# Reordering the attention pipeline step (last layer) on the tensor, scalar and vector engines

A Trainium2 kernel in raw Bass, reviewed for correctness before it was run.

## The reference

~~~python
import numpy as np
import jax
import jax.numpy as jnp
def _softmax(x, axis=-1):
    return jax.nn.softmax(x, axis=axis)
def _gelu(x):
    return jax.nn.gelu(x, approximate=True)
def _silu(x):
    return jax.nn.silu(x)
def _sigmoid(x):
    return jax.nn.sigmoid(x)
def _layernorm(x, axis=-1, eps=1e-05):
    m = jnp.mean(x, axis=axis, keepdims=True)
    v = jnp.var(x, axis=axis, keepdims=True)
    return (x - m) / jnp.sqrt(v + eps)
def _scatter_add(tgt, idx, src, axis=0):
    return tgt.at[idx].add(src)
def _segment_sum(src, seg, n):
    return jax.ops.segment_sum(src, seg, n)
kernel_name = 'mk_adj_preln_d4_adj_r2_29eb0b'
def setup_inputs(seed: int=0):
    np.random.seed(seed)
    _w = jnp.asarray
    def _rec_inputs():
        import jax
        import jax.numpy as jnp
        _gk = jax.random.key(seed)
        x = -0.000125 + 0.9999 * jax.random.normal(jax.random.fold_in(_gk, 1), (16, 512, 128), jnp.float32)
        _w = (1.0 + jnp.arange(512, dtype=jnp.float32)) ** (-0.5)
        _w = _w / _w.mean()
        _pij = jnp.clip(0.015625 * _w[:, None] * _w[None, :], 0.0, 1.0)
        _a = jax.random.uniform(jax.random.fold_in(_gk, 2), (512, 512)) < _pij
        _a = jnp.logical_or(_a, jnp.swapaxes(_a, -1, -2))
        _a = jnp.logical_or(_a, jnp.eye(512, dtype=bool))
        _af = _a.astype(jnp.float32)
        _af = _af * jax.random.uniform(jax.random.fold_in(_gk, 3), (512, 512), jnp.float32, 0.05, 0.000488281)
        adj = _af
        return (x, adj)
    x, adj = _rec_inputs()
    def _L0_gnn_setup():
        import jax, jax.numpy as jnp
        import numpy as np
        B, T, D, H = (64, 1024, 128, 128)
        MAX_SKIP = 4
        def _lstm_last(Wih, Whh, bih, bhh, xs):
            N, _, Hd = xs.shape
            bias = bih + bhh
            def step(carry, x_t):
                h, c = carry
                g = x_t @ Wih.T + h @ Whh.T + bias
                i, f, gg, o = jnp.split(g, 4, axis=-1)
                c = jax.nn.sigmoid(f) * c + jax.nn.sigmoid(i) * jnp.tanh(gg)
                h = jax.nn.sigmoid(o) * jnp.tanh(c)
                return ((h, c), None)
            init = (jnp.zeros((N, Hd), xs.dtype), jnp.zeros((N, Hd), xs.dtype))
            (h_last, _), _ = jax.lax.scan(step, init, jnp.swapaxes(xs, 0, 1))
            return h_last
        key = jax.random.key(seed)
        ks = jax.random.split(key, 8)
        s = 0.05
        x = jax.random.normal(ks[0], (B, T, D), jnp.float32)
        adj = jax.random.uniform(ks[1], (T, T), jnp.float32) / T
        Wg0 = jax.random.normal(ks[2], (D, H), jnp.float32) * s
        bg0 = jnp.zeros((H,), jnp.float32)
        Wg1 = jax.random.normal(ks[3], (H, H), jnp.float32) * s
        bg1 = jnp.zeros((H,), jnp.float32)
        Wih = jax.random.normal(ks[4], (MAX_SKIP, 4 * H, H), jnp.float32) * s
        Whh = jax.random.normal(ks[5], (MAX_SKIP, 4 * H, H), jnp.float32) * s
        bih = jax.random.normal(ks[6], (MAX_SKIP, 4 * H), jnp.float32) * s
        bhh = jax.random.normal(ks[7], (MAX_SKIP, 4 * H), jnp.float32) * s
        return dict(x=x, adj=adj, Wg0=Wg0, bg0=bg0, Wg1=Wg1, bg1=bg1, Wih=Wih, Whh=Whh, bih=bih, bhh=bhh)
    _L0_gnn_all = _L0_gnn_setup()
    _L0_gnn_in = {k: v for k, v in _L0_gnn_all.items() if k in ('Wg0', 'bg0', 'Wg1', 'bg1', 'Wih', 'Whh', 'bih', 'bhh')}
    del _L0_gnn_all
    def _L1_gnn_setup():
        import jax, jax.numpy as jnp
        import numpy as np
        ALPHA = 0.2
        key = jax.random.key(seed)
        k1, k2, k3, k4 = jax.random.split(key, 4)
        B, N, Fin, Fout = (8, 1024, 128, 128)
        h = jax.random.normal(k1, (B, N, Fin), dtype=jnp.float32)
        adj = jax.random.randint(k2, (N, N), 0, 2).astype(jnp.float32)
        adj = jnp.maximum(adj, jnp.eye(N, dtype=jnp.float32))
        def xavier(k, shape, gain=1.414):
            fan_in, fan_out = (shape[0], shape[1])
            a = gain * np.sqrt(6.0 / (fan_in + fan_out))
            return jax.random.uniform(k, shape, dtype=jnp.float32, minval=-a, maxval=a)
        W = xavier(k3, (Fin, Fout))
        a = xavier(k4, (2 * Fout, 1))
        return {'h': h, 'adj_matrix': adj, 'W': W, 'a': a}
    _L1_gnn_all = _L1_gnn_setup()
    _L1_gnn_in = {k: v for k, v in _L1_gnn_all.items() if k in ('W', 'a')}
    del _L1_gnn_all
    def _L2_gnn_setup():
        import jax, jax.numpy as jnp
        import numpy as np
        EPS = 1e-05
        def _batchnorm(x, gamma, beta):
            mu = jnp.mean(x, axis=0)
            var = jnp.var(x, axis=0)
            return (x - mu) * jax.lax.rsqrt(var + EPS) * gamma + beta
        key = jax.random.key(seed)
        ks = jax.random.split(key, 4)
        b, n, d, h, o = (32, 1024, 128, 256, 128)
        features = jax.random.normal(ks[0], (b, n, d), dtype=jnp.float32)
        A = jax.random.uniform(ks[1], (n, n), dtype=jnp.float32)
        lim1 = float(np.sqrt(6.0 / (d + h)))
        W1 = jax.random.uniform(ks[2], (h, d), minval=-lim1, maxval=lim1, dtype=jnp.float32)
        b1 = jnp.zeros((h,), jnp.float32)
        lim2 = float(np.sqrt(6.0 / (h + o)))
        W2 = jax.random.uniform(ks[3], (o, h), minval=-lim2, maxval=lim2, dtype=jnp.float32)
        b2 = jnp.zeros((o,), jnp.float32)
        g1 = jnp.ones((h,), jnp.float32)
        be1 = jnp.zeros((h,), jnp.float32)
        g2 = jnp.ones((o,), jnp.float32)
        be2 = jnp.zeros((o,), jnp.float32)
        return {'features': features, 'A': A, 'W1': W1, 'b1': b1, 'g1': g1, 'be1': be1, 'W2': W2, 'b2': b2, 'g2': g2, 'be2': be2}
    _L2_gnn_all = _L2_gnn_setup()
    _L2_gnn_in = {k: v for k, v in _L2_gnn_all.items() if k in ('W1', 'b1', 'g1', 'be1', 'W2', 'b2', 'g2', 'be2')}
    del _L2_gnn_all
    def _L3_gnn_setup():
        import jax, jax.numpy as jnp
        import numpy as np
        NEG = -1e+30
        key = jax.random.key(seed)
        ks = jax.random.split(key, 4)
        B, T, C = (4, 2048, 128)
        x = jax.random.normal(ks[0], (B, T, C), dtype=jnp.float32)
        adj_mask = jax.random.normal(ks[1], (T, T), dtype=jnp.float32)
        Wqkv = jax.random.normal(ks[2], (C, 3 * C), dtype=jnp.float32) * (1.0 / np.sqrt(C))
        Wo = jax.random.normal(ks[3], (C, C), dtype=jnp.float32) * (1.0 / np.sqrt(C))
        return {'x': x, 'adj_mask': adj_mask, 'Wqkv': Wqkv, 'Wo': Wo}
    _L3_gnn_all = _L3_gnn_setup()
    _L3_gnn_in = {k: v for k, v in _L3_gnn_all.items() if k in ('Wqkv', 'Wo')}
    del _L3_gnn_all
    return {'x': x, 'adj': adj, 'L0_gnn_Wg0': _L0_gnn_in['Wg0'], 'L0_gnn_bg0': _L0_gnn_in['bg0'], 'L0_gnn_Wg1': _L0_gnn_in['Wg1'], 'L0_gnn_bg1': _L0_gnn_in['bg1'], 'L0_gnn_Wih': _L0_gnn_in['Wih'], 'L0_gnn_Whh': _L0_gnn_in['Whh'], 'L0_gnn_bih': _L0_gnn_in['bih'], 'L0_gnn_bhh': _L0_gnn_in['bhh'], 'L1_gnn_W': _L1_gnn_in['W'], 'L1_gnn_a': _L1_gnn_in['a'], 'L2_gnn_W1': _L2_gnn_in['W1'], 'L2_gnn_b1': _L2_gnn_in['b1'], 'L2_gnn_g1': _L2_gnn_in['g1'], 'L2_gnn_be1': _L2_gnn_in['be1'], 'L2_gnn_W2': _L2_gnn_in['W2'], 'L2_gnn_b2': _L2_gnn_in['b2'], 'L2_gnn_g2': _L2_gnn_in['g2'], 'L2_gnn_be2': _L2_gnn_in['be2'], 'L3_gnn_Wqkv': _L3_gnn_in['Wqkv'], 'L3_gnn_Wo': _L3_gnn_in['Wo']}
def reference(x, adj, L0_gnn_Wg0, L0_gnn_bg0, L0_gnn_Wg1, L0_gnn_bg1, L0_gnn_Wih, L0_gnn_Whh, L0_gnn_bih, L0_gnn_bhh, L1_gnn_W, L1_gnn_a, L2_gnn_W1, L2_gnn_b1, L2_gnn_g1, L2_gnn_be1, L2_gnn_W2, L2_gnn_b2, L2_gnn_g2, L2_gnn_be2, L3_gnn_Wqkv, L3_gnn_Wo):
    import jax
    import jax.numpy as jnp
    def _L0_gnn_ref(x, adj, Wg0, bg0, Wg1, bg1, Wih, Whh, bih, bhh):
        import jax, jax.numpy as jnp
        import numpy as np
        B, T, D, H = (64, 1024, 128, 128)
        MAX_SKIP = 4
        def _lstm_last(Wih, Whh, bih, bhh, xs):
            N, _, Hd = xs.shape
            bias = bih + bhh
            def step(carry, x_t):
                h, c = carry
                g = x_t @ Wih.T + h @ Whh.T + bias
                i, f, gg, o = jnp.split(g, 4, axis=-1)
                c = jax.nn.sigmoid(f) * c + jax.nn.sigmoid(i) * jnp.tanh(gg)
                h = jax.nn.sigmoid(o) * jnp.tanh(c)
                return ((h, c), None)
            init = (jnp.zeros((N, Hd), xs.dtype), jnp.zeros((N, Hd), xs.dtype))
            (h_last, _), _ = jax.lax.scan(step, init, jnp.swapaxes(xs, 0, 1))
            return h_last
        h = jax.nn.relu(jnp.einsum('ts,bsh->bth', adj, x @ Wg0 + bg0))
        h = jax.nn.relu(jnp.einsum('ts,bsh->bth', adj, h @ Wg1 + bg1))
        Bv, Tv, Hd = h.shape
        for p in range(1, MAX_SKIP + 1):
            nw = Tv // p
            wins = h[:, :nw * p, :].reshape(Bv * nw, p, Hd)
            last = _lstm_last(Wih[p - 1], Whh[p - 1], bih[p - 1], bhh[p - 1], wins)
            idx = jnp.arange(nw) * p + (p - 1)
            h = h.at[:, idx, :].set(last.reshape(Bv, nw, Hd))
        return h
    def _L1_gnn_ref(h, adj_matrix, W, a):
        import jax, jax.numpy as jnp
        import numpy as np
        ALPHA = 0.2
        Fout = W.shape[1]
        Wh = jnp.einsum('bnf,fo->bno', h, W)
        a1, a2 = (a[:Fout, 0], a[Fout:, 0])
        s1 = Wh @ a1
        s2 = Wh @ a2
        e = s1[:, :, None] + s2[:, None, :]
        e = jnp.where(e >= 0, e, ALPHA * e)
        e = jnp.where(adj_matrix[None] == 0, -jnp.inf, e)
        attention = jax.nn.softmax(e, axis=-1)
        h_prime = jnp.einsum('bij,bjo->bio', attention, Wh)
        return h_prime
    def _L2_gnn_ref(features, A, W1, b1, g1, be1, W2, b2, g2, be2):
        import jax, jax.numpy as jnp
        import numpy as np
        EPS = 1e-05
        def _batchnorm(x, gamma, beta):
            mu = jnp.mean(x, axis=0)
            var = jnp.var(x, axis=0)
            return (x - mu) * jax.lax.rsqrt(var + EPS) * gamma + beta
        b, n, d = features.shape
        A_norm = A + jnp.eye(n, dtype=A.dtype)
        deg = jnp.sum(A_norm, axis=0) + jnp.sum(A_norm, axis=1) - jnp.diagonal(A_norm)
        dinv = jax.lax.rsqrt(deg)
        A_hat = A_norm * dinv[:, None] * dinv[None, :]
        agg = jnp.einsum('nm,bmd->bnd', A_hat, features)
        x = agg.reshape(-1, d)
        h = jax.nn.relu(_batchnorm(x @ W1.T + b1, g1, be1))
        out = h @ W2.T + b2
        out = _batchnorm(out, g2, be2)
        return out.reshape(b, n, -1)
    def _L3_gnn_ref(x, adj_mask, Wqkv, Wo):
        import jax, jax.numpy as jnp
        import numpy as np
        NEG = -1e+30
        B, T, C = x.shape
        qkv = x @ Wqkv
        q, k, v = jnp.split(qkv, 3, axis=-1)
        scale = 1.0 / jnp.sqrt(jnp.asarray(C, dtype=x.dtype))
        scores = jnp.einsum('btd,bsd->bts', q, k) * scale + adj_mask
        causal = jnp.tril(jnp.ones((T, T), dtype=bool))
        scores = jnp.where(causal, scores, NEG)
        attn = jax.nn.softmax(scores, axis=-1)
        y = jnp.einsum('bts,bsd->btd', attn, v)
        return y @ Wo
    h = jnp.maximum(_layernorm(x, axis=-1), 0.0)
    x = x + _L0_gnn_ref(h, adj, L0_gnn_Wg0, L0_gnn_bg0, L0_gnn_Wg1, L0_gnn_bg1, L0_gnn_Wih, L0_gnn_Whh, L0_gnn_bih, L0_gnn_bhh)
    h = jnp.maximum(_layernorm(x, axis=-1), 0.0)
    x = x + _L1_gnn_ref(h, adj, L1_gnn_W, L1_gnn_a)
    h = jnp.maximum(_layernorm(x, axis=-1), 0.0)
    x = x + _L2_gnn_ref(h, adj, L2_gnn_W1, L2_gnn_b1, L2_gnn_g1, L2_gnn_be1, L2_gnn_W2, L2_gnn_b2, L2_gnn_g2, L2_gnn_be2)
    h = jnp.maximum(_layernorm(x, axis=-1), 0.0)
    x = x + _L3_gnn_ref(h, adj, L3_gnn_Wqkv, L3_gnn_Wo)
    return x
_drawn_inputs = setup_inputs
def setup_inputs(seed=0):
    import zlib
    import numpy as np
    out = dict(_drawn_inputs(seed))
    spreads = {'L0_gnn_bg0': (0.0, 0.8),
     'L0_gnn_bg1': (0.0, 0.8),
     'L2_gnn_b1': (0.0, 0.8),
     'L2_gnn_g1': (1.0, 0.2),
     'L2_gnn_be1': (0.0, 0.1),
     'L2_gnn_b2': (0.0, 0.8),
     'L2_gnn_g2': (1.0, 0.2),
     'L2_gnn_be2': (0.0, 0.1)}
    factors = {'L0_gnn_Wg0': 7.939, 'L0_gnn_Wg1': 5.536, 'L0_gnn_Wih': 3.55, 'L0_gnn_Whh': 8.0}
    for name, (base, spread) in spreads.items():
        noise = np.random.default_rng([zlib.crc32(name.encode()), seed]).standard_normal(out[name].shape)
        drawn = base * np.exp(spread * noise) if base else spread * noise
        out[name] = jnp.asarray(drawn.astype(out[name].dtype))
    for name, factor in factors.items():
        out[name] = (out[name] * factor).astype(out[name].dtype)
    return out
~~~

## The kernel before

This version passed the check below.

Parts that the change does not touch are left out, as marked.

~~~python
from contextlib import ExitStack
import concourse.bass as bass
from concourse import mybir
F32 = mybir.dt.float32
F32R = mybir.dt.float32r
ALU = mybir.AluOpType
ACT = mybir.ActivationFunctionType
P = 128
NB, T, D = 16, 512, 128
CH = T // P
SKIP = 4
HALVES = 2
EPS = 1e-5
NEG = -1e30
SLOPE = 0.2
VECS = [("bih", 16), ("bg0", 1), ("b1", 2), ("g1", 2), ("be1", 2), ("b2", 1), ("g2", 1), ("be2", 1), ("a", 2)]
COL, _at = {}, 0
for _name, _n in VECS:
    COL[_name] = _at
    _at += _n
NVEC = _at
BHH_COL = 32
# ... lines 23 to 43 left out
def program(nc, x, adj, Wg0, bg0, Wg1, bg1, Wih, Whh, bih, bhh, gat_W, gat_a,
            W1, b1, g1, be1, W2, b2, g2, be2, Wqkv, Wo, out):
    ctx = ExitStack()
    with ctx:
        def sb(name, shape, dt=F32):
            return ctx.enter_context(nc.sbuf_tensor(name, shape, dt))
        def sem(name):
            return ctx.enter_context(nc.semaphore(name))
        bank = [ctx.enter_context(nc.psum_tensor(f"bank{i}", [P, 512], F32)) for i in range(8)]
        X = sb("x_stream", [P, NB, CH, D])
        A = sb("adj_rows", [P, CH, T])
# ... lines 55 to 62 left out
        V = sb("vec_cols", [P, 48])
# ... lines 64 to 72 left out
        w_qk = sb("w_qk", [P, P])
        w_vo = sb("w_vo", [P, P])
        bg1_all = sb("bg1_all", [P, P])
        deg = sb("deg", [P, CH])
# ... lines 77 to 103 left out
        SR = sb("scratch_r", [P, 8192], F32R)
        SF = sb("scratch_f", [P, 9728])
# ... lines 106 to 125 left out
        N = carve(SF, 0, 4, CH, D)
# ... lines 127 to 143 left out
        TG = carve(SF, 0, 2, 4, T)
        CC = carve(SF, 4096, 2, T)
        TC = carve(SF, 5120, 2, T)
        HF = carve(SF, 6144, 2, T)
        TA = carve(SF, 7168, T)
        TB = carve(SF, 7680, T)
        HT = carve(SF, 2048, T)
        AG = carve(SF, 2560, T)
        U = carve(SF, 3072, 2, CH, T)
        PT = carve(SF, 7168, CH, T)
        NT = carve(SF, 9216, T)
        OS = carve(SF, 9216, T)
# ... lines 156 to 158 left out
        RZ = carve(SF, 2048, 2, HALVES, T)
# ... lines 160 to 257 left out
        GATES = (0, 2, 1, 3)
# ... lines 259 to 266 left out
        def lstm_walk(p, emit):
            R_ = lstm_units(p)[2]
# ... lines 269 to 277 left out
        def lstm_loop(eng, body):
            for p in range(1, SKIP + 1):
                R_ = lstm_units(p)[2]
# ... lines 281 to 286 left out
        GROUPS = [("adj", 0), ("adj", 1), ("adj", 2), ("adj", 3), ("vec", 0), ("bg1", 0), ("rowsum", 0),
# ... lines 288 to 290 left out
        BANKS = [3, 4, 5, 6, 7, 7, 7] + [7] * 7 + [0, 1, 2, 3, 4, 5, 6] + [4, 5, 6, 7]
        BEFORE_GCN, FIRST_STEPS, AFTER = range(0, 4), {2: range(4, 7)}, {
            NB: range(7, 8), NB + 1: range(8, 9), NB + 2: range(9, 11), NB + 3: range(11, 13), NB + 4: range(13, 14)}
        WITH_GCN = {**FIRST_STEPS, **AFTER}
        LSTM_WEIGHTS = range(14, 21)
        A_HAT = range(21, 25)
# ... lines 297 to 383 left out
        def _(pe):
# ... lines 385 to 509 left out
            def back_to_rows(st, s):
# ... lines 511 to 514 left out
                transposes4(0, [HT[:, c * P:(c + 1) * P] for c in range(CH)]).then_inc(s["t1"], 1)
            def rows_to_col(st, s, nth):
                b, r = st.b(1), st.ring(1, 4)
                pe.wait_ge(ln_normed, nth * NB + b + 1)
                if st.from_(1, 1):
                    pe.wait_ge(s["nt"], b)
                transposes4(1, [N[:, r, c, :] for c in range(CH)]).then_inc(s["t2"], 1)
            def attend(st, s):
                b, r = st.b(4), st.ring(4, 4)
                pe.wait_ge(s["pt_act"], 2 * b + 2)
# ... lines 525 to 530 left out
                mm.then_inc(s["ag_mm"], 1)
            def project_out(st, s, w):
                pe.wait_ge(s["ag"], st.b(4) + 1)
                for c in range(CH):
                    mm = pe.matmul(bank[7][:, c * P:(c + 1) * P], AG[:, c * P:(c + 1) * P], w, start=True, stop=True)
                mm.then_inc(s["out_mm"], 1)
            def probs_t(st, s, c, bk):
                b = st.b(3)
                pe.wait_ge(s["exp"], 4 * b + c + 1)
# ... lines 540 to 546 left out
            def gat_step(st):
# ... lines 548 to 551 left out
                if st.has(1):
                    rows_to_col(st, gat, 1)
                if st.has(4):
                    attend(st, gat)
                if st.has(3):
                    probs_t(st, gat, 0, 4)
                if st.has(4):
                    project_out(st, gat, gat_w[:, :])
                if st.has(3):
                    probs_t(st, gat, 1, 4)
                if st.has(1):
                    b, r = st.b(1), st.ring(1, 2)
                    pe.wait_ge(gat["nt"], b + 1)
                    if st.from_(1, 2):
                        pe.wait_ge(gat["u"], 4 * b - 4)
                    pe.matmul(bank[2 + r][:, :], gat_v2[:, :], NT, start=True, stop=True)
                    if st.has(0):
                        pe.wait_ge(gat["x_new"], b + 2)
                    for c in range(CH):
                        mm = pe.matmul(bank[0][:, c:c + 1], NT[:, c * P:(c + 1) * P], gat_v[:, 0:1],
                                       start=True, stop=True)
                    mm.then_inc(gat["proj"], 1)
                if st.has(3):
                    probs_t(st, gat, 2, 4)
                    probs_t(st, gat, 3, 4)
            pe.wait_ge(all_gates, SUB[SKIP + 1])
            pipeline(pe, 8, 4, 4, gat_step, lambda j: prepare(A_HAT if j == 0 else ()))
            def l2_step(st):
                if st.has(2):
                    b, r = st.b(2), st.ring(2, 2)
                    pe.wait_ge(l2_split, b + 1)
                    if st.from_(2, 2):
                        pe.wait_ge(l2_agg_split, b - 1)
                    for c in range(CH):
                        mm = product(pe, bank[r][:, :], (Nh[:, r, c, :], Nl[:, r, c, :]), (Ath[:, c, :], Atl[:, c, :]),
                                     c == 0, c == CH - 1)
                    mm.then_inc(l2_agg, 1)
                if st.has(3):
                    b, r = st.b(3), st.ring(3, 2)
                    pe.wait_ge(l2_agg_split, b + 1)
                    if st.from_(3, 2):
                        pe.wait_ge(l2_zstats, b - 1)
                    for h in range(HALVES):
                        mm = product(pe, bank[2 + 2 * r + h][:, :], (bn_wh[:, h, :], bn_wl[:, h, :]),
                                     (colb(Ch, b), colb(Cl, b)))
                    mm.then_inc(l2_z, 1)
            pe.wait_ge(gat["final"], NB)
            pipeline(pe, 6, 2, 3, l2_step)
            def l2b_step(st):
                if st.has(0):
                    b, r = st.b(0), st.ring(0, 2)
                    if st.from_(0, 2):
                        pe.wait_ge(l2_relu, b - 1)
                    for h in range(HALVES):
                        mm = product(pe, bank[2 * r + h][:, :], (bn_wh[:, h, :], bn_wl[:, h, :]),
                                     (colb(Ch, b), colb(Cl, b)))
                    mm.then_inc(l2_z2, 1)
                if st.has(1):
                    b, r = st.b(1), st.ring(1, 2)
                    pe.wait_ge(l2_r_split, b + 1)
                    if st.from_(1, 2):
                        pe.wait_ge(l2_o_split, b - 1)
                    for h in range(HALVES):
                        mm = product(pe, bank[4 + r][:, :], (bn_wh[:, 2 + h, :], bn_wl[:, 2 + h, :]),
                                     (Rh[:, r, h, :], Rl[:, r, h, :]), h == 0, h == HALVES - 1)
                    mm.then_inc(l2_o, 1)
            pe.wait_ge(l2_zstats, NB)
            pipeline(pe, 4, 2, 1, l2b_step)
            def att_step(st):
                def scores(c):
                    b, r = st.b(2), st.ring(2, 2)
                    w = (c + 1) * P
                    if c >= 2 or st.from_(2, 1):
                        pe.wait_ge(att["u"], 4 * b + c - 1)
                    q = slice(c * P, w)
                    product(pe, bank[3 + c % 2][:, 0:w], (QTh[:, r, q], QTl[:, r, q]),
                            (NTh[:, r, 0:w], NTl[:, r, 0:w])).then_inc(att["sc"], 1)
                if st.has(0):
                    back_to_rows(st, att)
                if st.has(1):
                    rows_to_col(st, att, 3)
                if st.has(4):
                    attend(st, att)
                if st.has(2):
                    pe.wait_ge(att["qt"], st.b(2) + 1)
                    scores(0)
                    scores(1)
                if st.has(3):
                    probs_t(st, att, 0, 5)
                if st.has(1):
                    b, r = st.b(1), st.ring(1, 2)
                    pe.wait_ge(att["nt"], b + 1)
                    if st.from_(1, 1):
                        pe.wait_ge(att["qt"], b)
                    product(pe, bank[2][:, :], (w_qkh, w_qkl), (NTh[:, r, :], NTl[:, r, :])).then_inc(att["proj"], 1)
                if st.has(2):
                    scores(2)
                if st.has(3):
                    probs_t(st, att, 1, 5)
                if st.has(4):
                    project_out(st, att, w_vo[:, :])
                if st.has(2):
                    scores(3)
                if st.has(3):
                    probs_t(st, att, 2, 5)
                    probs_t(st, att, 3, 5)
            pe.wait_ge(att["w_split"], 1)
            pe.wait_ge(l2_o_split, NB)
            pipeline(pe, 8, 4, 4, att_step)
        @block.scalar
        def _(act):
            act.wait_ge(consts, 6)
            act.activation(s1x[:, 0:1], ones[:, 0:1], ACT.Tanh)
            act.activation(ones_r[:, :], ones[:, :], ACT.Copy).then_inc(prep_hi, 1)
            act.wait_ge(in_gcn_w, 32)
            act.activation(gcn_wh[:, :, :], gcn_w32[:, :, :], ACT.Copy).then_inc(prep_hi, 1)
            def prepare(groups):
                for g in groups:
                    kind, c = GROUPS[g]
                    bk = bank[BANKS[g]][:, :]
                    if kind in ("adj", "bnw", "wih", "whh"):
                        act.wait_ge(prep_mm, g + 1)
                    if kind == "adj":
                        i = act.activation(Ath[:, c, :], bk, ACT.Copy)
                    elif kind == "bnw":
                        i = act.activation(bn_wh[:, :, :].rearrange("p a b -> p (a b)"), bk, ACT.Copy)
                    elif kind == "wih":
                        i = act.activation(WXh[:, c, :], bk, ACT.Copy, scale=1.0 if c == 0 else 0.5)
                    elif kind == "whh":
                        i = act.activation(WHh[:, c, :], bk, ACT.Copy, scale=0.5)
                    elif kind == "ahat":
                        act.wait_ge(ahat_tmp, c + 1)
                        i = act.activation(Ath[:, c, :], Th[:, c, :], ACT.Copy)
                    else:
                        continue
                    i.then_inc(prep_hi, 1)
            def gcn_step(st):
                if st.has(1):
                    b = st.b(1)
                    if st.from_(1, 2):
                        act.wait_ge(gcn_h, b - 1)
                    ln_apply(act, st, 1, 0, 2)
                if st.has(2):
                    b, r = st.b(2), st.ring(2, 2)
                    act.wait_ge(gcn_agg, b + 1)
                    if st.from_(2, 2):
                        act.wait_ge(gcn_z, b - 1)
                    act.activation(Gh[:, r, :], bank[r][:, :], ACT.Copy).then_inc(gcn_agg_hi, 1)
                if st.has(3):
                    b, r = st.b(3), st.ring(3, 2)
                    act.wait_ge(gcn_z_sum, b + 1)
                    if st.from_(3, 2):
                        act.wait_ge(gcn_y, b - 1)
                    act.activation(Zh[:, r, :], T1[:, r, :], ACT.Relu).then_inc(gcn_z_hi, 1)
                if st.has(4):
                    b, r = st.b(4), st.ring(4, 2)
                    act.wait_ge(gcn_y_sum, b + 1)
                    if st.from_(4, 2):
                        act.wait_ge(gcn_o, b - 1)
                    act.activation(Yh[:, r, :, :].rearrange("p a b -> p (a b)"), T2[:, r, :],
                                   ACT.Copy).then_inc(gcn_y_hi, 1)
                if st.has(5):
                    b = st.b(5)
                    act.wait_ge(gcn_o, b + 1)
                    act.activation(colb(Ch, b), bank[6][:, :], ACT.Relu).then_inc(gcn_o_hi, 1)
            pipeline(act, 6, 2, 5, gcn_step, lambda j: prepare(BEFORE_GCN if j == 0 else WITH_GCN.get(j, ())))
            act.wait_ge(gcn_o_split, NB)
            prepare(LSTM_WEIGHTS)
            def lstm_pair(p, r):
                def gates(s, k):
                    q = SUB[p] + (r * p + s) * 2 + k
                    order = [g for g in GATES if s > 0 or g != 1]
                    base = GAT0[p] + r * 2 * (4 * p - 1) + (k * 3 if s == 0 else 6 + (s - 1) * 8 + k * 4)
                    if not (p == 1 and isinstance(r, int) and r == 0):
                        act.wait_ge(h_full, q - 1)
# ... lines 727 to 746 left out
            lstm_loop(act, lstm_pair)
            def pt_copy(st, lag, c, s, bk):
                b = st.b(lag)
                act.wait_ge(s["pt_mm"], 4 * b + c + 1)
# ... lines 751 to 753 left out
                act.activation(PT[:, 0:n, c * P:(c + 1) * P],
                               bank[bk][:, 0:n * P].rearrange("p (a b) -> p a b", b=P), ACT.Copy).then_inc(s["pt_act"], 1)
            def exp_row(st, lag, c, s):
                b, r = st.b(lag), st.ring(lag, 2)
                w = T if s is gat else (c + 1) * P
                if c == 0:
                    act.wait_ge(s["bias"], b + 1)
                    if s is gat:
                        act.wait_ge(s["v"], 4 * b + 4)
                    if st.from_(lag, 2):
                        act.wait_ge(s["rden"], b - 1)
                act.activation(U[:, r, c, 0:w], U[:, r, c, 0:w], ACT.Exp, bias=soft_b[:, r, c:c + 1],
                               accum_out=den[:, r, c:c + 1]).then_inc(s["exp"], 1)
            def attended(st, lag, s):
                b = st.b(lag)
                act.wait_ge(s["ag_mm"], b + 1)
                if st.from_(lag, 1):
                    act.wait_ge(s["out_mm"], b)
                act.activation(AG, bank[7][:, :], ACT.Copy).then_inc(s["ag"], 1)
            def gat_step(st):
                def relu_part(c):
                    b = st.b(2)
                    if c == 0:
                        act.wait_ge(gat["s1_8"], b + 1)
                    act.wait_ge(gat["u"], 4 * b + c + 1)
                    if c >= 1 or st.from_(2, 1):
                        act.wait_ge(gat["v"], 4 * b + c)
                    act.activation(bank[6][:, :], U[:, st.ring(2, 2), c, :], ACT.Relu, bias=s1x[:, c:c + 1],
                                   scale=1.0 - SLOPE).then_inc(gat["relu"], 1)
                for c in range(CH):
                    if st.has(3):
                        exp_row(st, 3, c, gat)
                    if st.has(2):
                        relu_part(c)
                    if st.has(4) and c == 2:
                        attended(st, 4, gat)
                    if st.has(1) and c == 0:
                        b = st.b(1)
                        act.wait_ge(gat["t2"], b + 1)
                        if st.from_(1, 1):
                            act.wait_ge(gat["proj"], b)
                        act.activation(NT, bank[1][:, :], ACT.Copy).then_inc(gat["nt"], 1)
                if st.has(3):
                    pt_copy(st, 3, 0, gat, 4)
                    pt_copy(st, 3, 2, gat, 4)
                if st.has(0):
                    if st.from_(0, 4):
                        act.wait_ge(gat["ag_mm"], st.b(0) - 3)
                    ln_apply(act, st, 0, 1, 4)
            act.wait_ge(h_split, SUB[SKIP + 1])
            pipeline(act, 8, 4, 4, gat_step, lambda j: prepare(A_HAT if j == 0 else ()))
            def l2_step(st):
                if st.has(1):
                    if st.from_(1, 2):
                        act.wait_ge(l2_split, st.b(1) - 1)
                    ln_apply(act, st, 1, 2, 2)
                if st.has(2):
                    b, r = st.b(2), st.ring(2, 2)
                    act.wait_ge(l2_agg, b + 1)
                    act.activation(colb(Ch, b), bank[r][:, :], ACT.Copy).then_inc(l2_agg_hi, 1)
            act.wait_ge(gat["final"], NB)
            pipeline(act, 6, 2, 3, l2_step)
            def l2b_step(st):
                if st.has(0):
                    b, r = st.b(0), st.ring(0, 2)
                    act.wait_ge(l2_z2, b + 1)
                    if st.from_(0, 2):
                        act.wait_ge(l2_r_split, b - 1)
                    for h in range(HALVES):
                        i = act.activation(RZ[:, r, h, :], bank[2 * r + h][:, :], ACT.Relu, bias=bbi[:, h:h + 1],
                                           scale=bsc[:, h:h + 1])
                    i.then_inc(l2_relu, 1)
                if st.has(1):
                    b, r = st.b(1), st.ring(1, 2)
                    act.wait_ge(l2_o, b + 1)
                    act.activation(colb(Ch, b), bank[4 + r][:, :], ACT.Copy).then_inc(l2_o_hi, 1)
            act.wait_ge(bn_ready, 1)
            pipeline(act, 4, 2, 1, l2b_step)
            def att_step(st):
                if st.has(2):
                    b, r = st.b(2), st.ring(2, 2)
                    act.wait_ge(att["t2"], b + 1)
                    if st.from_(2, 2):
                        act.wait_ge(att["sc"], 4 * b - 4)
                    act.activation(NTh[:, r, :], bank[1][:, :], ACT.Copy).then_inc(att["nt_hi"], 1)
                if st.has(4):
                    exp_row(st, 4, 0, att)
                    exp_row(st, 4, 1, att)
                    pt_copy(st, 4, 0, att, 5)
                    exp_row(st, 4, 2, att)
                if st.has(5):
                    attended(st, 5, att)
                if st.has(2):
                    b, r = st.b(2), st.ring(2, 2)
                    act.wait_ge(att["proj"], b + 1)
                    act.activation(QTh[:, r, :], bank[2][:, :], ACT.Copy).then_inc(att["qt_hi"], 1)
                if st.has(4):
                    exp_row(st, 4, 3, att)
                if st.has(0):
                    b = st.b(0)
                    act.wait_ge(att["bn_in"], b + 1)
                    if st.from_(0, 1):
                        act.wait_ge(att["t1"], b)
                    act.activation(HT, OS, ACT.Identity, bias=bbi[:, 2:3], scale=bsc[:, 2:3]).then_inc(att["col"], 1)
                if st.has(4):
                    pt_copy(st, 4, 2, att, 5)
                if st.has(1):
                    if st.from_(1, 4):
                        act.wait_ge(att["ag_mm"], st.b(1) - 3)
                    ln_apply(act, st, 1, 3, 4)
            act.wait_ge(l2_o_split, NB)
            act.activation(w_qkh, w_qk[:, :], ACT.Copy).then_inc(att["w_hi"], 1)
            act.wait_ge(bn_ready, 2)
            pipeline(act, 8, 4, 5, att_step)
        @block.vector
        def _(dve):
            n = [0]
            def then(i):
                n[0] += 1
                i.then_inc(dve_chain, 1)
                dve.wait_ge(dve_chain, n[0])
            hi = [2]
            def split_lo(dst, src, hi_ap, scale=None):
                hi[0] += 1
                dve.wait_ge(prep_hi, hi[0])
                h = hi_ap.bitcast(F32)
                if scale is None:
                    i = dve.tensor_tensor(dst, src, h, ALU.subtract)
                else:
                    i = dve.scalar_tensor_tensor(out=dst, in0=src, scalar=scale, in1=h, op0=ALU.mult, op1=ALU.subtract)
                return i
            def prepare_gcn():
                dve.wait_ge(prep_hi, 2)
                then(dve.tensor_tensor(gcn_wl[:, :, :], gcn_w32[:, :, :], gcn_wh[:, :, :].bitcast(F32), ALU.subtract))
                prepare(BEFORE_GCN)
                for c in range(CH):
                    i = dve.tensor_tensor(diag_blocks[:, c, :], A[:, c, c * P:(c + 1) * P], ident[:, :], ALU.mult)
                i.then_inc(diag_ready, 1)
            def prepare(groups):
                for g in groups:
                    kind, c = GROUPS[g]
                    bk = bank[BANKS[g]][:, :]
                    if kind not in ("adj", "bnw", "wih", "whh"):
                        dve.wait_ge(prep_mm, g + 1)
                    if kind == "vec":
                        then(dve.tensor_copy(V[:, 0:NVEC], bk[:, 0:NVEC]))
                        then(dve.tensor_copy(V[:, BHH_COL:BHH_COL + 16], bk[:, BHH_COL:BHH_COL + 16]))
                        lb = lstm_bias[:, :, :].rearrange("p a b -> p (a b)")
                        then(dve.tensor_tensor(lb, V[:, 0:16], V[:, BHH_COL:BHH_COL + 16], ALU.add))
                        for s in (slice(0, 2), slice(3, 4)):
                            then(dve.tensor_scalar(lstm_bias[:, :, s], lstm_bias[:, :, s], 0.5, None, ALU.mult))
                        i = dve.tensor_copy(s1[:, 0:1], V[:, 0:1])
                    elif kind == "adj":
                        i = split_lo(Atl[:, c, :], bk, Ath[:, c, :])
                    elif kind == "rowsum":
                        then(dve.tensor_copy(deg_rows, bk))
                        i = dve.tensor_scalar(bias_deg, deg_rows, V[:, COL["bg0"]:COL["bg0"] + 1], None, ALU.mult)
                    elif kind == "colsum":
                        i = dve.tensor_tensor(deg_t, bk, deg_rows, ALU.add)
                    elif kind == "diag":
                        dve.wait_ge(prep_done, g)
                        i = dve.scalar_tensor_tensor(out=deg_rows, in0=deg_t, scalar=1.0, in1=bk, op0=ALU.add,
                                                     op1=ALU.subtract)
                    elif kind == "bg1":
                        i = dve.tensor_copy(bg1_all[:, :], bk[:, 0:P])
                    elif kind == "tw":
                        i = dve.tensor_copy(tw.rearrange("p a b -> p (a b)"), bk)
                    elif kind == "bnw":
                        i = split_lo(bn_wl[:, :, :].rearrange("p a b -> p (a b)"), bk,
                                     bn_wh[:, :, :].rearrange("p a b -> p (a b)"))
                    elif kind == "fold":
                        then(dve.tensor_copy(gat_v[:, :], bk[:, 0:2]))
                        then(dve.tensor_scalar(gat_v2[:, :], ones[:, :], gat_v[:, 1:2], None, ALU.mult))
                        then(dve.tensor_scalar(w_qk[:, :], bk[:, P:2 * P], float(D) ** -0.5, None, ALU.mult))
                        i = dve.tensor_copy(w_vo[:, :], bk[:, 2 * P:3 * P])
                    elif kind == "deg":
                        dve.tensor_copy(deg[:, :], bk.rearrange("p (c q) -> p c q", q=P)[:, :, 0]).then_inc(deg_ready, 1)
# ... lines 931 to 1049 left out
            PARTS = {1: 0}
# ... lines 1051 to 1053 left out
            def xb(b):
                return X[:, bass.ds(b, 1), :, :].rearrange("p o c d -> p (o c d)")
            def pt_copy(st, c, s, bk):
                b = st.b(3)
                dve.wait_ge(s["pt_mm"], 4 * b + c + 1)
# ... lines 1059 to 1061 left out
                dve.tensor_copy(PT[:, 0:m, c * P:(c + 1) * P],
                                bank[bk + 1][:, 0:m * P].rearrange("p (a b) -> p a b", b=P)).then_inc(s["pt_dve"], 1)
            def add_out(st, s):
                b, r = st.b(4), st.ring(4, 2)
                if st.from_(4, 1):
# ... lines 1067 to 1075 left out
            def gat_step(st):
                def u_row(c):
                    b, r = st.b(2), st.ring(2, 2)
                    dve.tensor_tensor_reduce(U[:, r, c, :], bank[2 + r][:, :], A[:, c, :], 1.0, NEG, ALU.add,
# ... lines 1080 to 1085 left out
                if st.has(2):
# ... lines 1087 to 1094 left out
                    dve.tensor_scalar(s1x[:, :], s1[:, :], 1.0 - SLOPE, None, ALU.mult).then_inc(gat["s1_8"], 1)
                    u_row(0)
                    u_row(1)
                    v_row(0)
                if st.has(0):
# ... lines 1100 to 1103 left out
                if st.has(2):
                    apart(dve)
                    u_row(2)
                    v_row(1)
                if st.has(0):
                    dve.wait_ge(gat["x_new"], st.b(0) + 1)
                    ln_stats(dve, st, 0, 1)
                if st.has(2):
                    apart(dve)
                    u_row(3)
                    v_row(2)
                if st.has(4):
                    add_out(st, gat)
                if st.has(3):
                    pt_copy(st, 1, gat, 4)
                if st.has(2):
                    v_row(3)
# ... lines 1121 to 1129 left out
                if st.has(3):
                    pt_copy(st, 3, gat, 4)
            dve.wait_ge(h_split, SUB[SKIP + 1])
            for c in range(CH):
# ... lines 1134 to 1154 left out
                    dve.wait_ge(l2_hi, b + 1)
                    dve.tensor_tensor(Nl[:, r, :, :], N[:, r, :, :], Nh[:, r, :, :].bitcast(F32),
                                      ALU.subtract).then_inc(l2_split, 1)
                if st.has(2):
                    b, r = st.b(2), st.ring(2, 2)
                    dve.wait_ge(l2_agg_hi, b + 1)
                    dve.tensor_tensor(colb(Cl, b), bank[r][:, :], colb(Ch, b).bitcast(F32),
                                      ALU.subtract).then_inc(l2_agg_split, 1)
                if st.has(3):
                    b, r = st.b(3), st.ring(3, 2)
                    dve.wait_ge(l2_z, b + 1)
                    apart(dve)
                    for h in range(HALVES):
                        i = dve.bn_stats(bst1[:, h, bass.ds(b, 1), :].rearrange("p o s -> p (o s)"),
                                         bank[2 + 2 * r + h][:, :])
                    i.then_inc(l2_zstats, 1)
            dve.wait_ge(gat["final"], NB)
            pipeline(dve, 6, 2, 3, l2_step)
            def bn_params(lo, hi_, gain, beta, bias, k):
                w = slice(lo, hi_)
                then(dve.tensor_scalar(bve[:, w], bmv[:, w, 1], 1.0, EPS, ALU.mult, ALU.add))
                then(dve.tensor_tensor(bmb[:, w], bmv[:, w, 0], bias, ALU.add))
                dve.tensor_tensor(bsh[:, w], bias, bmb[:, w], ALU.subtract).then_inc(bn_var, 1)
                dve.wait_ge(bn_var, k)
                dve.wait_ge(bn_rs, k)
                then(dve.tensor_tensor(bsc[:, w], brs[:, w], gain, ALU.mult))
                then(dve.tensor_tensor(bms[:, w], bsh[:, w], bsc[:, w], ALU.mult))
                dve.tensor_tensor(bbi[:, w], bms[:, w], beta, ALU.add).then_inc(bn_ready, 1)
            dve.wait_ge(l2_zstats, NB)
            for h in range(HALVES):
                then(dve.bn_aggr(bmv[:, h, :], bst1[:, h, :, :].rearrange("p b s -> p (b s)")))
            bn_params(0, 2, V[:, COL["g1"]:COL["g1"] + 2], V[:, COL["be1"]:COL["be1"] + 2],
                      V[:, COL["b1"]:COL["b1"] + 2], 1)
            def l2b_step(st):
                if st.has(0):
                    b, r = st.b(0), st.ring(0, 2)
                    dve.wait_ge(l2_relu, b + 1)
                    if st.from_(0, 2):
                        dve.wait_ge(l2_o, b - 1)
                    dve.tensor_copy(Rh[:, r, :, :], RZ[:, r, :, :]).then_inc(l2_r_hi, 1)
                    dve.wait_ge(l2_r_hi, b + 1)
                    dve.tensor_tensor(Rl[:, r, :, :], RZ[:, r, :, :], Rh[:, r, :, :].bitcast(F32),
                                      ALU.subtract).then_inc(l2_r_split, 1)
                if st.has(1):
                    b, r = st.b(1), st.ring(1, 2)
                    dve.wait_ge(l2_o_hi, b + 1)
                    apart(dve)
                    dve.bn_stats(bst2[:, bass.ds(b, 1), :].rearrange("p o s -> p (o s)"),
                                 bank[4 + r][:, :]).then_inc(l2_o_stats, 1)
                    dve.tensor_tensor(colb(Cl, b), bank[4 + r][:, :], colb(Ch, b).bitcast(F32),
                                      ALU.subtract).then_inc(l2_o_split, 1)
            pipeline(dve, 4, 2, 1, l2b_step)
            dve.wait_ge(l2_o_stats, NB)
            then(dve.bn_aggr(bmv[:, 2, :], bst2[:, :, :].rearrange("p b s -> p (b s)")))
            bn_params(2, 3, V[:, COL["g2"]:COL["g2"] + 1], V[:, COL["be2"]:COL["be2"] + 1],
                      V[:, COL["b2"]:COL["b2"] + 1], 2)
            def att_step(st):
                def u_row(c):
                    b, r = st.b(2), st.ring(2, 2)
                    w = (c + 1) * P
                    dve.wait_ge(att["sc"], 4 * b + c + 1)
                    if c == 0 and st.from_(2, 2):
                        dve.wait_ge(att["pt_mm"], 4 * b - 4)
                    apart(dve)
                    dve.tensor_tensor_reduce(U[:, r, c, 0:w], bank[3 + c % 2][:, 0:w], A[:, c, 0:w], 1.0, NEG,
                                             ALU.add, ALU.max, top[:, c:c + 1]).then_inc(att["u"], 1)
                def low(dst, bk, high):
                    return dve.tensor_tensor(dst, bank[bk][:, :], high.bitcast(F32), ALU.subtract)
                if st.has(0):
                    b = st.b(0)
                    dve.wait_ge(att["t1"], b + 1)
                    dve.tensor_tensor(xb(b), bank[0][:, :], xb(b), ALU.add).then_inc(att["x_new"], 1)
                    dve.wait_ge(att["x_new"], b + 1)
                    ln_stats(dve, st, 0, 3)
                if st.has(1):
                    b, r = st.b(1), st.ring(1, 2)
                    dve.wait_ge(att["nt_hi"], b + 1)
                    low(NTl[:, r, :], 1, NTh[:, r, :]).then_inc(att["nt"], 1)
                if st.has(2):
                    u_row(0)
                    u_row(1)
                if st.has(3):
                    pt_copy(st, 1, att, 5)
                if st.has(2):
                    u_row(2)
                if st.has(1):
                    b, r = st.b(1), st.ring(1, 2)
                    dve.wait_ge(att["qt_hi"], b + 1)
                    low(QTl[:, r, :], 2, QTh[:, r, :]).then_inc(att["qt"], 1)
                if st.has(2):
                    u_row(3)
                    b, r = st.b(2), st.ring(2, 2)
                    dve.wait_ge(att["u"], 4 * b + 4)
                    if st.from_(2, 2):
                        dve.wait_ge(att["exp"], 4 * b - 4)
                    dve.tensor_scalar(soft_b[:, r, :], top[:, :], -1.0, None, ALU.mult).then_inc(att["bias"], 1)
                if st.has(4):
                    add_out(st, att)
                if st.has(3):
                    pt_copy(st, 3, att, 5)
            dve.wait_ge(att["w_hi"], 1)
            dve.tensor_tensor(w_qkl, w_qk[:, :], w_qkh.bitcast(F32), ALU.subtract).then_inc(att["w_split"], 1)
            dve.wait_ge(causal_ready, CH)
            pipeline(dve, 8, 4, 4, att_step)
INPUTS = ["x", "adj", "L0_gnn_Wg0", "L0_gnn_bg0", "L0_gnn_Wg1", "L0_gnn_bg1", "L0_gnn_Wih", "L0_gnn_Whh",
          "L0_gnn_bih", "L0_gnn_bhh", "L1_gnn_W", "L1_gnn_a", "L2_gnn_W1", "L2_gnn_b1", "L2_gnn_g1", "L2_gnn_be1",
          "L2_gnn_W2", "L2_gnn_b2", "L2_gnn_g2", "L2_gnn_be2", "L3_gnn_Wqkv", "L3_gnn_Wo"]
def kernel(**inputs):
    import numpy as np
    import concourse.bacc as bacc
    from concourse.bass_utils import run_bass_kernel_spmd
    nc = bacc.Bacc("TRN2", target_bir_lowering=False, num_devices=1)
    arrays, args = {}, []
    for name in INPUTS:
        a = np.ascontiguousarray(inputs[name])
        arrays[f"in_{name}"] = a
        args.append(nc.dram_tensor(f"in_{name}", a.shape, mybir.dt.from_np(a.dtype), kind="ExternalInput").ap())
    args.append(nc.dram_tensor("out_x", (NB, T, D), F32, kind="ExternalOutput").ap())
    program(nc, *args)
    r = run_bass_kernel_spmd(nc, [arrays], core_ids=[0])
    return r.results[0]["out_x"]
~~~

## The change

The change reorders work inside one step of the software-pipelined attention layer so that each engine starts on operands that were ready in the previous step. The tensor engine issues the first two score blocks before `attend` and the row-to-column transposes, pairs the first two probability transposes, and delays the query projection. The scalar engine runs three exponentials first, and the vector engine takes the first two `u_row` calls and `add_out` earlier. Pipeline lags, rings, PSUM banks and semaphore counts are unchanged; the aim is less stalling between engines.

~~~diff
--- before.py
+++ after.py
@@ -627,30 +627,29 @@
                     product(pe, bank[3 + c % 2][:, 0:w], (QTh[:, r, q], QTl[:, r, q]),
                             (NTh[:, r, 0:w], NTl[:, r, 0:w])).then_inc(att["sc"], 1)
                 if st.has(0):
                     back_to_rows(st, att)
-                if st.has(1):
-                    rows_to_col(st, att, 3)
-                if st.has(4):
-                    attend(st, att)
                 if st.has(2):
                     pe.wait_ge(att["qt"], st.b(2) + 1)
                     scores(0)
                     scores(1)
+                if st.has(4):
+                    attend(st, att)
+                if st.has(1):
+                    rows_to_col(st, att, 3)
                 if st.has(3):
                     probs_t(st, att, 0, 5)
+                    probs_t(st, att, 1, 5)
+                if st.has(2):
+                    scores(2)
+                if st.has(4):
+                    project_out(st, att, w_vo[:, :])
                 if st.has(1):
                     b, r = st.b(1), st.ring(1, 2)
                     pe.wait_ge(att["nt"], b + 1)
                     if st.from_(1, 1):
                         pe.wait_ge(att["qt"], b)
                     product(pe, bank[2][:, :], (w_qkh, w_qkl), (NTh[:, r, :], NTl[:, r, :])).then_inc(att["proj"], 1)
-                if st.has(2):
-                    scores(2)
-                if st.has(3):
-                    probs_t(st, att, 1, 5)
-                if st.has(4):
-                    project_out(st, att, w_vo[:, :])
                 if st.has(2):
                     scores(3)
                 if st.has(3):
                     probs_t(st, att, 2, 5)
@@ -829,27 +828,26 @@
                     act.activation(colb(Ch, b), bank[4 + r][:, :], ACT.Copy).then_inc(l2_o_hi, 1)
             act.wait_ge(bn_ready, 1)
             pipeline(act, 4, 2, 1, l2b_step)
             def att_step(st):
+                if st.has(4):
+                    for c in range(3):
+                        exp_row(st, 4, c, att)
                 if st.has(2):
                     b, r = st.b(2), st.ring(2, 2)
                     act.wait_ge(att["t2"], b + 1)
                     if st.from_(2, 2):
                         act.wait_ge(att["sc"], 4 * b - 4)
                     act.activation(NTh[:, r, :], bank[1][:, :], ACT.Copy).then_inc(att["nt_hi"], 1)
-                if st.has(4):
-                    exp_row(st, 4, 0, att)
-                    exp_row(st, 4, 1, att)
-                    pt_copy(st, 4, 0, att, 5)
-                    exp_row(st, 4, 2, att)
                 if st.has(5):
                     attended(st, 5, att)
+                if st.has(4):
+                    pt_copy(st, 4, 0, att, 5)
+                    exp_row(st, 4, 3, att)
                 if st.has(2):
                     b, r = st.b(2), st.ring(2, 2)
                     act.wait_ge(att["proj"], b + 1)
                     act.activation(QTh[:, r, :], bank[2][:, :], ACT.Copy).then_inc(att["qt_hi"], 1)
-                if st.has(4):
-                    exp_row(st, 4, 3, att)
                 if st.has(0):
                     b = st.b(0)
                     act.wait_ge(att["bn_in"], b + 1)
                     if st.from_(0, 1):
@@ -1225,19 +1223,21 @@
                     dve.wait_ge(att["t1"], b + 1)
                     dve.tensor_tensor(xb(b), bank[0][:, :], xb(b), ALU.add).then_inc(att["x_new"], 1)
                     dve.wait_ge(att["x_new"], b + 1)
                     ln_stats(dve, st, 0, 3)
+                if st.has(2):
+                    u_row(0)
+                    u_row(1)
                 if st.has(1):
                     b, r = st.b(1), st.ring(1, 2)
                     dve.wait_ge(att["nt_hi"], b + 1)
                     low(NTl[:, r, :], 1, NTh[:, r, :]).then_inc(att["nt"], 1)
-                if st.has(2):
-                    u_row(0)
-                    u_row(1)
                 if st.has(3):
                     pt_copy(st, 1, att, 5)
                 if st.has(2):
                     u_row(2)
+                if st.has(4):
+                    add_out(st, att)
                 if st.has(1):
                     b, r = st.b(1), st.ring(1, 2)
                     dve.wait_ge(att["qt_hi"], b + 1)
                     low(QTl[:, r, :], 2, QTh[:, r, :]).then_inc(att["qt"], 1)
@@ -1247,10 +1247,8 @@
                     dve.wait_ge(att["u"], 4 * b + 4)
                     if st.from_(2, 2):
                         dve.wait_ge(att["exp"], 4 * b - 4)
                     dve.tensor_scalar(soft_b[:, r, :], top[:, :], -1.0, None, ALU.mult).then_inc(att["bias"], 1)
-                if st.has(4):
-                    add_out(st, att)
                 if st.has(3):
                     pt_copy(st, 3, att, 5)
             dve.wait_ge(att["w_hi"], 1)
             dve.tensor_tensor(w_qkl, w_qk[:, :], w_qkh.bitcast(F32), ALU.subtract).then_inc(att["w_split"], 1)
~~~

## The check

The check is the build for the chip, then a run in the instruction-level simulator with its race detector on. The run must end, and the outputs must be finite and agree with the reference within bounds. The ways it can end:

A. it passes
B. a data race: two accesses to the same memory (SBUF, PSUM or DRAM) that nothing orders, a PSUM bank conflict among them
C. a semaphore race: a wait that different increments can meet, or an increment or clear that is not ordered with a wait and can change what the wait sees
D. deadlock or hang: instructions wait on each other for ever, whether the build finds the cycle, the simulator stops, or the run times out
E. NaN or inf turns up in an output or on the way
F. wrong values: finite, but they differ from the reference by more than the check allows
G. a read of memory that was never written or still holds another tile's data, or an access out of bounds
H. the build refuses the kernel: no space, an operand or instruction that the hardware rules do not allow, or a check of the builder such as low-precision accumulation
I. the chip stops the program with an error

## The review, before the run

Notation: PE step k and DVE step k align with ACT step k+1, because ACT uses lags 2, 4 and 5 where the others use 1, 3 and 4.

**Deadlock, the first risk of a reorder.** New PE order: back_to_rows(k), scores 0 and 1 (k-2), attend(k-4), rows_to_col(k-1), probs 0 and 1 (k-3), scores 2, project_out(k-4), proj(k-1), scores 3, probs 2 and 3.
- Scores 0 and 1 need `qt` >= k-1 and `u` >= 4(k-2)-1 and 4(k-2). All come from DVE step k-1.
- attend needs `pt_act` from ACT step k and the DVE copies from step k-1.
- rows_to_col needs `ln_normed` from ACT step k and `nt` >= k-1 from DVE step k-1.
- Probs 0 and 1 need exponentials 0 and 1, now first in ACT step k+1. Those need `bias` >= k-2 and `rden` >= k-4, both from DVE step k-1.
- Scores 2 needs u_row(0), which follows scores 0.
- project_out needs `ag`. ACT reaches `attended` after NTh, whose `t2` comes from rows_to_col earlier in this PE step.
- proj needs `nt` >= k: NTl after NTh, same source.
- Scores 3 needs u_row(1).
- Probs 2 and 3 need exp_row 3 and the copies of probs 0 and 1. Both pt_copy calls wait on transposes already issued.
- DVE add_out(k-4) waits for project_out, which precedes proj. QTl, u_row(3) and the bias can therefore sit behind it.

No edge points back. Fill and drain drop items without adding edges: at ACT step 4, exp_row(0) waits for the bias of DVE step 2; at k=19 only attend(15), `attended`, project_out and add_out remain.

**PSUM banks.**
- Bank 1: rows_to_col waits `nt` >= b, and DVE reads after `nt_hi`. Safe.
- Bank 2: proj waits `qt` >= b. Safe.
- Banks 3 and 4: `pe.wait_ge(att["u"], 4 * b + c - 1)` still names the previous reader of the same bank.
- Banks 5 and 6: attend(b-1) still precedes probs_t(b) on PE, so all copies of batch b-1 are complete. Probs 2 and 3 rely on waits in elided lines of `probs_t`, which are unchanged.
- Bank 7: add_out(k-5) still precedes pt_copy 3 (k-4) on DVE, and attend(k-4) needs that copy. Even an implicit order survives.

**SBUF buffers.**
- NTh and QTh have two slots. ACT's `sc` >= 4b-4 means every score of batch b-2 is done, and NTl and QTl inherit that through `nt_hi` and `qt_hi`.
- U: u_row(0) waits `pt_mm` >= 4b-4, so its old slot has been transposed.
- PT: probs_t(b) follows attend(b-1) on PE, so the `pt_mm` wait already protects the single buffer.
- N has four slots, and `att["ag_mm"] >= b-3` still guards ln_apply.
- AG waits `out_mm` >= b.
- soft_b waits `exp` >= 4b-4. den is guarded by `rden`.
- add_out loses the soft_b `exp` wait in front of it. However, pt_copy 3 of the same batch, one DVE step earlier, already waited for all four transposes and so for all four exponentials.

**Counts.** Every semaphore keeps one producing engine and its order within a batch: `u`, `exp` and `sc` still count 0, 1, 2, 3. No new wait value appears.

**Least trusted place: `top`.** soft_b(b-1) reads `top`, and u_row(0) of batch b rewrites column 0. While lag 0 is active, DVE's own `x_new` wait separates them. At k=16 and 17 that block is absent. The old PE order also linked them, since attend's wait on pt_copy 3 preceded the score. Scores 0 now comes before attend, so that link is gone. What remains is a write after a read on one in-order engine, with pt_copy 3 and `apart(dve)` between. The Trainium skill's PSUM page describes Vector as strict FIFO, and its VectorE page warns of same-engine reads after writes; this is the opposite direction. It would fail only if the detector demands a semaphore for that too.

**Numerics, shapes, dtypes.** Same instructions on the same operands. Nothing is read before its first write, and no new operand forms appear for the build.

Chances: A 82%, B 8%, C 1%, D 5%, E 0.5%, F 1.5%, G 1%, H 0.5%, I 0.5%.

Forecast: A.

## The result

The version failed with a data race.

~~~text
RaceCondition: Single-core race (core 0)
WRITE(row_top) without proper synchronization with prior op READ(row_top) which is DVE instruction #1798, but this WRITE is only synchronized with DVE instructions through #1797.
Prior Instruction I-9153 : DVE TensorScalarPtr wait:S[att_exp]>=R[DVE_tmp_9092] out=[dt.float32@soft_bias_set+4:[[8, 128], [1, 4]]] in=[dt.float32@row_top_set:[[4, 128], [1, 4]], -1] op0=AluOpType.mult reverse0=False op1=AluOpType.bypass reverse1=False apply_transpose=False is_tensor_scalar_addr=False is_scalar_tensor_tensor=False is_tensor_tensor_scan=False negate_second_output=False  update:S[att_bias]++1
Current Instruction I-9161 : DVE TENSOR_TENSOR_REDUCE_ADD_MAX out=[dt.float32@scratch_f_set+3072:[[9728, 128], [1, 128]], dt.float32@row_top_set:[[4, 128], [1, 1]]] in=[dt.float32@bank3_set:[[512, 128], [1, 128]], dt.float32@adj_rows_set:[[2048, 128], [1, 128]], -1000000000000000000000000000000, 1] isa_opcode=174 verify=True op_name=TENSOR_TENSOR_REDUCE_ADD_MAX rd1_en=True subdim=0 shape=CustomDveShape.TTSS imm2=0.0 row=1 perf_max=0 stateful=False 
~~~

## The repair

A later version passed the same check. Against the failing version:

~~~diff
--- before.py
+++ after.py
@@ -1207,18 +1207,20 @@
             bn_params(2, 3, V[:, COL["g2"]:COL["g2"] + 1], V[:, COL["be2"]:COL["be2"] + 1],
                       V[:, COL["b2"]:COL["b2"] + 1], 2)
             def att_step(st):
                 def u_row(c):
                     b, r = st.b(2), st.ring(2, 2)
                     w = (c + 1) * P
                     dve.wait_ge(att["sc"], 4 * b + c + 1)
                     if c == 0 and st.from_(2, 2):
                         dve.wait_ge(att["pt_mm"], 4 * b - 4)
+                    if c == 0 and st.from_(2, 1):
+                        dve.wait_ge(att["bias"], b)
                     apart(dve)
                     dve.tensor_tensor_reduce(U[:, r, c, 0:w], bank[3 + c % 2][:, 0:w], A[:, c, 0:w], 1.0, NEG,
                                              ALU.add, ALU.max, top[:, c:c + 1]).then_inc(att["u"], 1)
                 def low(dst, bk, high):
                     return dve.tensor_tensor(dst, bank[bk][:, :], high.bitcast(F32), ALU.subtract)
                 if st.has(0):
                     b = st.b(0)
                     dve.wait_ge(att["t1"], b + 1)
                     dve.tensor_tensor(xb(b), bank[0][:, :], xb(b), ALU.add).then_inc(att["x_new"], 1)
~~~

## Why

**The two accesses.** The message names a write and an earlier read of `row_top`, which the code calls `top`, both on the vector engine.
- The read is I-9153, the line `dve.tensor_scalar(soft_b[:, r, :], top[:, :], -1.0, None, ALU.mult)`. It waits on `att_exp`, updates `att_bias`, and writes `soft_bias_set+4`, which is ring slot 1.
- The write is I-9161, `u_row(0)`. It reads `bank3` with width 128, outputs `U` at 3072 (slot 0), and writes one element per partition of `row_top`.

So the reader's batch is odd and the writer's is the next, even one.

**Which trip.** In DVE step k, `u_row(0)` handles batch k-2. The previous reader is the `soft_b` line of batch k-3, in step k-1. While lag 0 is active (k up to 15), step k first runs the `x_new` add and `dve.wait_ge(att["x_new"], b + 1)`. That wait proves earlier vector work complete. At k=16 the block is absent. The writer is then batch 14 and the reader batch 13, which fits the slots, taking `ring` as the batch modulo 2 (its body is left out).

**What orders them at k=16.** `u_row(0)` waits for `sc` >= 57, the first score block of batch 14.
- Before the change, PE step 16 ran `attend` of batch 12 ahead of that block. `attend` must wait for the vector engine's probability copies. The last of these, `pt_copy(st, 3, att, 5)` of batch 12, stands after the `soft_b` line in DVE step 15. Its completion therefore carried the reader's completion to PE and back through `sc`. The `pt_dve` wait itself is among the lines left out.
- After the change, `scores(0)` precedes `attend`. Its remaining waits are `qt` >= 15 and `u` >= 55. The vector instructions that satisfy them, `QTl` of batch 14 and `u_row(2)` of batch 13, both stand before the `soft_b` line.
- The `pt_mm` >= 52 wait covers batch 12's transposes. They need batch 12's exponentials, hence `bias` only up to 13, one short of batch 13's increment.
- The vector engine's own `dve.wait_ge(att["u"], 4 * b + 4)` reaches `u_row(3)` of batch 13, the engine instruction just before `soft_b` in code. That fits "only synchronized with DVE instructions through #1797" against #1798. The detector's numbering is not shown, so this match is a reading.

Program order on one engine, by itself, did not count for the detector here. It wanted a wait that proves the read finished.

**The repair.** The whole repair is `dve.wait_ge(att["bias"], b)` under `if c == 0 and st.from_(2, 1):`. Each batch increments `bias` once, so for batch 14 the value 14 means the `soft_b` of batches 0 to 13 have completed. The awaited instruction is earlier on the same queue, so no cycle can form. Later rows inherit the wait by program order. Batch 0 has no previous reader in this layer and is skipped. This is a real ordering edge on the reader's own completion, and it holds wherever PE places its work. It cures the race rather than hiding it.

**What is not at fault.** The moves of `project_out` and the second `probs_t` do not carry the lost edge. Moving `u_row` above the `NTl` subtraction lost nothing that the old version relied on. In the old scalar order `NTh` ran before the exponentials that wait on batch 13's bias. In the new scalar order those exponentials come first, so by the code `NTl` kept ahead of `u_row` would have ordered step 16; step 17 has no `NTl`, so it would have gained no such edge.

**Not settled.** Restoring only the order of `attend` before `scores(0)` was not run. No run shows whether values would have come out wrong without the detector.

## On a chip

Nothing shown proves harm on a chip. The Trainium skill's page "VectorE: DVE Perf Modes" measures stale same-engine reads after writes, but reports no case of a later write overtaking an earlier read. The copy `pt_copy(st, 3, att, 5)` also stands between the two accesses, so damage is unlikely but not excluded.

## The review in hindsight

The review found the exact place. It named `top`, the pair `soft_b` and `u_row(0)`, the steps 16 and 17 where the `x_new` block is absent, and the link through `attend` that the reorder removed. It then gave B 8 percent and forecast A.

What went wrong is the weight given to "It would fail only if the detector demands a semaphore for that too." The condition itself was right. The forecast treated it as unlikely, without a line to support that in-order issue on one engine satisfies the detector for a write after a read. "Strict FIFO" speaks of issue order, not of proven completion.

The code hinted otherwise. The vector engine waits on its own semaphores throughout: `then(...)` with `dve_chain`, `dve.wait_ge(att["x_new"], b + 1)`, `dve.wait_ge(att["u"], 4 * b + 4)`. Most of these guard reads after writes, so they do not settle the other direction alone. They do show that program order on this engine was not taken as ordering for those accesses. With the old edge shown gone and no wait in its place, the suspicion was still open and should have decided the letter.

The checks of deadlock, banks and counts agree with the later pass, which kept the whole reorder and added a single wait.

## What to carry to other kernels

When a pipelined step is reordered on several engines, look for orderings that held only through a detour, such as a vector result reaching another vector instruction by way of a tensor-engine wait, and recompute them. Include accesses on the same engine: in this run the detector refused a write after a read on one in-order queue because no wait proved the read complete. Trace the drain steps separately, because a wait in a stage that has run out of batches is not issued in those steps and orders nothing there. For a single buffer rewritten each batch, check in every step that some wait proves the previous reader complete before the first write; the repair here waits on the reader's own completion semaphore.
